# A change to a kernel

A Trainium2 kernel in raw Bass. Each change is traced through the code before it is run; then its result is given, and at the end why.

## The inputs

The reference program's inputs, by name, type and shape:

~~~text
x: float32 [16, 64, 512]
ctx_2048: float32 [16, 1601, 512]
L0_xattn_conv_w: float32 [64, 64]
L0_xattn_conv_b: float32 [64]
L0_xattn_bn_gamma: float32 [64]
L0_xattn_bn_beta: float32 [64]
L0_attn_Wq: float32 [512, 512]
L0_attn_Wk: float32 [512, 512]
L0_attn_Wv: float32 [512, 512]
L0_attn_Wo: float32 [512, 512]
L0_ffn_w1: float32 [2048, 512]
L0_ffn_g1: float32 [512]
L0_ffn_w2: float32 [512, 2048]
L0_ffn_g2: float32 [2048]
L1_xattn_decay: float32 []
L1_xattn_W_in: float32 [512, 512]
L1_xattn_b_in: float32 [512]
L1_xattn_W_out: float32 [512, 512]
L1_xattn_b_out: float32 [512]
L1_xattn_gamma: float32 [512]
L1_xattn_beta: float32 [512]
L1_attn_Wq: float32 [512, 512]
L1_attn_Wk: float32 [128, 512]
L1_attn_Wv: float32 [128, 512]
L1_attn_Wo: float32 [512, 512]
L1_ffn_gate_w: float32 [8, 512]
L1_ffn_gate_b: float32 [8]
L1_ffn_W1: float32 [8, 256, 512]
L1_ffn_W2: float32 [8, 512, 256]
L1_ffn_W3: float32 [8, 256, 512]
L1_ffn_Ws1: float32 [256, 512]
L1_ffn_Ws2: float32 [512, 256]
L1_ffn_Ws3: float32 [256, 512]
~~~

## The kernel

This version passes the check below. Parts that the changes do not touch are left out, as marked.

~~~python
import concourse.bass as bass
from concourse import mybir
from contextlib import ExitStack
F32 = mybir.dt.float32
F32R = mybir.dt.float32r
BF16 = mybir.dt.bfloat16
ALU = mybir.AluOpType
ACT = mybir.ActivationFunctionType
AX = mybir.AxisListType
P = 128
B, T, D = 16, 64, 512
NP = B // 2
KC = D // P
M = 1601
MF = M // P
ML = M - MF * P
# ... lines 17 to 25 left out
    def sb(self, name, shape, dt=F32):
        return self.ctx.enter_context(self.nc.sbuf_tensor(f"{self.name}_{name}", shape, dt))
    def ps(self, name, shape, dt=F32):
        return self.ctx.enter_context(self.nc.psum_tensor(f"{self.name}_{name}", shape, dt))
    def sem(self, name):
        self.sems.append(self.nc.alloc_semaphore(name=f"{self.name}_{name}"))
        return self.sems[-1]
# ... lines 33 to 38 left out
        self.eng, self.sem, self.n = eng, sem, 0
    def link(self, ins):
        self.n += 1
        ins.then_inc(self.sem, 1)
        self.eng.wait_ge(self.sem, self.n)
def bc(ap, *shape):
    return ap.to_broadcast(list(shape))
class Norm:
# ... lines 47 to 77 left out
    def vector_copy(self, nc, dve, p):
        cols = slice(p * P, (p + 1) * P)
        bank = self.ring[p % 2][:].rearrange("p (k n) -> p k n", k=KC)
# ... lines 81 to 111 left out
class Ternary:
    HC, PC = 4096, 1024
# ... lines 114 to 117 left out
        self.src = [w[n].rearrange("p a n -> p (a n)") for n in ("f1", "f2")]
        self.w1, self.w2 = ph.sb("w1", [P, KC, F], BF16), ph.sb("w2", [P, F // P, D], BF16)
        self.sums = ph.sb("sums", [P, 2, 4])
        self.part, self.total = ph.sb("part", [P, 2]), ph.sb("total", [P, 2])
        self.scale = ph.sb("scale", [P, 2, 2])
        self.sign = ph.sb("sign", [P, F // P])
    def scratch(self, ph):
        self.raw = ph.sb("tern_raw", [P, 2, self.HC])
# ... lines 126 to 151 left out
    def all_partitions(self, nc, pool, m):
        pool.wait_ge(self.s_part, m + 1)
        nc.gpsimd.partition_all_reduce(self.total[:, m:m + 1], self.part[:, m:m + 1], P,
                                       bass.bass_isa.ReduceOp.add).then_inc(self.s_tot, 1)
    def set_scale(self, nc, dve, m):
# ... lines 157 to 161 left out
        nc.vector.reciprocal(c[:, 1:2], c[:, 0:1]).then_inc(self.s_sc, 1)
        dve.wait_ge(self.s_sc, 2 * m + 2)
        if m == 1:
# ... lines 165 to 167 left out
            nc.vector.tensor_scalar(self.sign[:], self.sign[:], 1.0, c[:, 1:2], ALU.subtract, ALU.mult).then_inc(self.s_sgn, 1)
            dve.wait_ge(self.s_sgn, 2)
    def clip(self, nc, dve, n):
        i, j = n // 4, n % 4
        out, src = self.piece[:, n % 2, :], self.raw[:, i % 2, j * self.PC:(j + 1) * self.PC]
# ... lines 173 to 183 left out
        nc.vector.tensor_scalar(out, out, -1.0, ROUND, ALU.max, ALU.add).then_inc(self.s_clip, 1)
    def finish(self, nc, act, n):
# ... lines 186 to 189 left out
        nc.scalar.activation(dst[:, c:c + self.PC], self.piece[:, n % 2, :], ACT.Copy, bias=-ROUND).then_inc(self.s_w, 1)
def constants(nc, g):
    ph = Phase(nc, "const")
    made, used = ph.sem("made"), ph.sem("zeroed")
    with nc.Block() as block:
        @block.gpsimd
        def _(pool):
            pool.memset(g.ident[:], 0.0).then_inc(used, 1)
            pool.memset(g.identb[:], 0.0).then_inc(used, 1)
            pool.memset(g.flip[:], 0.0).then_inc(used, 1)
            pool.memset(g.causal[:], 0.0).then_inc(used, 1)
# ... lines 201 to 218 left out
def phase_a(nc, g, w):
    ph = Phase(nc, "a")
    sb, ps, sem = ph.sb, ph.ps, ph.sem
# ... lines 222 to 248 left out
    s_x, s_cw = sem("x"), sem("weights")
# ... lines 250 to 256 left out
    s_en, s_mx, s_exp, s_cws, s_a2p, s_a2 = (sem(n) for n in ("energy", "max", "exp", "cws", "a2_psum", "a2"))
    s_out, s_oc, s_bp, s_bn, s_y, s_xy = (sem(n) for n in ("out_psum", "out_read", "bn_psum", "bn_coef", "y", "x_added"))
# ... lines 259 to 304 left out
    with nc.Block() as block:
        @block.sync
        def _(sp):
# ... lines 308 to 312 left out
            for q in range(NP):
                sp.dma_start(g.X[:, q, :], xv[:, q, :]).then_inc(s_x, 16)
# ... lines 315 to 329 left out
        def _(pool):
            for n, src in enumerate((w["conv_b"], w["bn_gamma"], w["bn_beta"])):
                for h in range(2):
                    pool.dma_start(vec[h * T:(h + 1) * T, n:n + 1], src.rearrange("(c o) -> c o", o=1)).then_inc(s_cw, 16)
            pool.dma_start(vec[:, 3:4], w["decay"].to_broadcast([P, 1])).then_inc(s_d, 16)
# ... lines 335 to 341 left out
            for p in range(NP):
                pool.wait_ge(s_xn, p + 1)
                pool.tensor_tensor(g.X[:, p, :], g.X[:, p, :], xn[:, p % 2, :], ALU.add).then_inc(s_xt, 1)
                pool.tensor_scalar(xt[:, p, :], xn[:, p % 2, :], vec[:, 0:1], None, ALU.subtract).then_inc(s_xt, 1)
            for p in range(NP):
                pool.wait_ge(s_y, p + 1)
                pool.tensor_tensor(g.X[:, p, :], g.X[:, p, :], y[:, p % 2, :], ALU.add).then_inc(s_xy, 1)
            pool.wait_ge(s_xy, NP)
        @block.vector
        def _(dve):
            ch = Chain(dve, s_dch)
            dve.wait_ge(s_x, NP * 16)
            for p in range(NP):
                nc.vector.bn_stats(st[:, p, :], g.X[:, p, :]).then_inc(s_stat, 1)
# ... lines 356 to 359 left out
            nc.vector.tensor_scalar(sd[:], mv[:, :, 1], LN_EPS, None, ALU.add).then_inc(s_stat, 1)
            dve.wait_ge(s_sd, 1)
            ch.link(nc.vector.reciprocal(rstd[:], sd[:]))
            for p in range(NP):
# ... lines 364 to 366 left out
                nc.vector.tensor_scalar(xn[:, p % 2, :], g.X[:, p, :], mv[:, p, 0:1], rstd[:, p:p + 1],
                                        ALU.subtract, ALU.mult).then_inc(s_xn, 1)
# ... lines 369 to 374 left out
            nc.vector.tensor_reduce(g.wtot[:], wrow[:, T - 1:], AX.X, ALU.add).then_inc(s_wr, 1)
# ... lines 376 to 384 left out
            def take_out(p, h):
                dve.wait_ge(s_out, 2 * p + h + 1)
                rows = slice(h * T, (h + 1) * T)
                r = T * (1 - h)
                nc.vector.tensor_tensor(xt[rows, p, :], xt[rows, p, :], out[h][rows, :], ALU.subtract).then_inc(s_oc, 1)
# ... lines 390 to 392 left out
            def soft_max(p):
                dve.wait_ge(s_en, p + 1)
                if p >= 1:
                    dve.wait_ge(s_exp, p)
                nc.vector.tensor_reduce(nmax[:], en[:, 0:M], AX.X, ALU.max, negate=True).then_inc(s_mx, 1)
                dve.wait_ge(s_exp, p + 1)
# ... lines 399 to 402 left out
            def take_a2(p):
                for c in range(5):
                    n = 3 if c < 4 else 1
                    rows = P if c < 4 else ML
                    dve.wait_ge(s_a2p, 5 * p + c + 1)
                    bank = en[:, 512 * c:512 * c + 390] if c < 4 else ring[0][0:ML, 0:130]
# ... lines 409 to 422 left out
            for what in order_of("dve"):
                if what[0] == "T":
                    _, b, c, k = what
# ... lines 426 to 433 left out
            dve.wait_ge(s_oc, 2 * NP)
# ... lines 435 to 439 left out
            nc.vector.tensor_tensor(bn[:, 1:2], bn[:, 1:2], bn[:, 2:3], ALU.add).then_inc(s_bn, 1)
# ... lines 441 to 444 left out
            nc.vector.tensor_scalar(bn[:, 8:9], bn[:, 7:8], LN_EPS, None, ALU.add).then_inc(s_ev, 1)
# ... lines 446 to 449 left out
            nc.vector.tensor_tensor(bn[:, 13:14], vec[:, 2:3], bn[:, 12:13], ALU.subtract).then_inc(s_bn, 1)
# ... lines 451 to 454 left out
        def _(act):
            act.wait_ge(s_stat, 2 * NP + 1)
            nc.scalar.activation(sd[:], sd[:], ACT.Sqrt).then_inc(s_sd, 1)
            for p in range(NP):
                act.wait_ge(s_xnt, p + 1)
                nc.scalar.activation(xnT[:, :, p * P:(p + 1) * P], ring[p % 2][:].rearrange("p (k n) -> p k n", k=KC),
                                     ACT.Copy).then_inc(s_xnc, 1)
            act.wait_ge(s_d, 16)
            nc.scalar.activation(kk[:, 0:1], vec[:, 3:4], ACT.Exp, scale=-1.0).then_inc(s_k, 1)
            n = 0
            for what in order_of("act"):
                if what[0] == "T":
                    _, b, c, k = what
                    act.wait_ge(s_t[0], n + 1)
                    nc.scalar.activation(ctT[:, (4 * b + c) % 2, k, 0:chunk_cols(c)], ring[0][:, 0:chunk_cols(c)],
                                         ACT.Copy).then_inc(s_tc[0], 1)
                    n += 1
                else:
                    p = what[1]
                    act.wait_ge(s_mx, p + 1)
                    if p >= 1:
                        act.wait_ge(s_a2p, 5 * p)
                    nc.scalar.activation(E[:], en[:, 0:M], ACT.Exp, bias=nmax[:, 0:1], accum_out=rsum[:, 0:1])\
                        .then_inc(s_exp, 1)
# ... lines 479 to 487 left out
        def _(pe):
# ... lines 489 to 507 left out
            for s in pe_order():
                if s[0] == "T":
                    _, b, c, k = s
# ... lines 511 to 526 left out
                elif s[0] == "E":
                    _, b, c, k = s
# ... lines 529 to 538 left out
                elif s[0] == "O":
                    _, b, i = s
                    p, h = b // 2, b % 2
                    if i == 0:
                        pe.wait_ge(s_a2, 5 * (p + 1))
                        if p >= 1:
                            pe.wait_ge(s_oc, b - 1)
                            pe.wait_ge(s_ws, b - 1)
                    rows = P if i < MF else ML
# ... lines 548 to 552 left out
                elif s[0] == "A":
                    p = s[1]
                    pe.wait_ge(s_cws, p + 1)
                    for c in range(5):
                        if c == 4:
                            pe.wait_ge(s_tc[0], nt[0])
                        for j in range(3 if c < 4 else 1):
                            rows = P if c < 4 else ML
# ... lines 561 to 568 left out
def phase_b(nc, g, w, tern):
    ph = Phase(nc, "b")
    sb, ps, sem = ph.sb, ph.ps, ph.sem
# ... lines 572 to 587 left out
    s_qv, s_qvc, s_kp, s_kc, s_op = (sem(n) for n in ("qv_psum", "qv", "k_psum", "k", "out_psum"))
    s_sc, s_mx, s_nm, s_exp = sem("scores"), sem("max"), sem("nmax"), sem("exp")
    s_wt, s_wtc, s_av, s_ri, s_at, s_x = sem("wT_psum"), sem("wT"), sem("av_psum"), sem("rinv"), sem("aT"), sem("x")
    U = 2 * EC
    with nc.Block() as block:
        @block.sync
        def _(sp):
# ... lines 595 to 600 left out
        def _(pool):
# ... lines 602 to 604 left out
        def _(dve):
            def add_out(p):
                dve.wait_ge(s_op, p + 1)
                nc.vector.tensor_tensor(g.X[:, p, :], g.X[:, p, :], proj[1][:], ALU.add).then_inc(s_x, 1)
                dve.wait_ge(s_x, p + 1)
                nc.vector.bn_stats(g.st[:, p, :], g.X[:, p, :])
            norm.vector(nc, dve)
            for u in range(NP * U + 2):
# ... lines 613 to 618 left out
                if u < NP * U:
                    dve.wait_ge(s_sc, u + 1)
                    if u >= 4:
                        dve.wait_ge(s_exp, u - 3)
                    nc.vector.tensor_reduce(nmax[:, u % 4:u % 4 + 1], sc[u % 2][:], AX.X, ALU.max, negate=True)\
                        .then_inc(s_mx, 1)
                    dve.wait_ge(s_mx, u + 1)
# ... lines 626 to 628 left out
                if v >= 0:
                    p, h, e = v // U, v % U // EC, v % EC
                    dve.wait_ge(s_exp, v + 1)
                    nc.vector.reciprocal(rinv[:, v % 4:v % 4 + 1], rsum[:, v % 4:v % 4 + 1]).then_inc(s_ri, 1)
# ... lines 633 to 639 left out
            dve.wait_ge(s_x, NP)
        @block.scalar
        def _(act):
            def copy_proj(p):
                act.wait_ge(s_qv, 2 * p + 1)
                nc.scalar.activation(qk[:, p % 2, 0, :], proj[0][:], ACT.Copy).then_inc(s_qvc, 1)
                act.wait_ge(s_kp, p + 1)
                nc.scalar.activation(qk[:, p % 2, 1, :], proj[1][:], ACT.Copy).then_inc(s_kc, 1)
                act.wait_ge(s_qv, 2 * p + 2)
                nc.scalar.activation(vT[:, p % 2].rearrange("p k n -> p (k n)"), proj[0][:], ACT.Copy).then_inc(s_qvc, 1)
            norm.scalar(nc, act)
            copy_proj(0)
            for u in range(NP * U + 1):
                if u < NP * U:
# ... lines 654 to 658 left out
                    nc.scalar.activation(wts[:, u % 2, :], sc[u % 2][:], ACT.Exp, bias=nmax[:, u % 4:u % 4 + 1],
                                         scale=0.25, accum_out=rsum[:, u % 4:u % 4 + 1]).then_inc(s_exp, 1)
# ... lines 661 to 674 left out
        def _(pe):
            norm.tensor(nc, pe)
            xT = norm.xnT
            def project(p):
                tok = slice(p * P, (p + 1) * P)
                for j, n in enumerate("qkv"):
                    if p == 0:
                        pe.wait_ge(s_w[j], 16)
                    if n != "k" and 2 * p + j // 2 >= 1:
                        pe.wait_ge(s_qvc, 2 * p + j // 2)
                    if n == "k" and p >= 1:
                        pe.wait_ge(s_kc, p)
                        if p >= 2:
                            pe.wait_ge(s_x, p - 1)
                    if n != "v":
                        for k in range(KC):
                            last = nc.tensor.matmul(proj[j][:], xT[:, k, tok], wt[n][:, k, :],
                                                    start=(k == 0), stop=(k == KC - 1))
                        last.then_inc(s_qv if n == "q" else s_kp, 1)
                    else:
                        for f in range(KC):
                            for k in range(KC):
                                last = nc.tensor.matmul(proj[0][:, f * P:(f + 1) * P], wt["v"][:, k, f * P:(f + 1) * P],
                                                        xT[:, k, tok], start=(k == 0), stop=(k == KC - 1))
                        last.then_inc(s_qv, 1)
            def project_out(p):
# ... lines 701 to 703 left out
                if p + 1 < NP:
                    pe.wait_ge(s_kc, p + 2)
# ... lines 706 to 709 left out
            def scores(u):
                p, h, e = u // U, u % U // EC, u % EC
                if u % U == 0:
                    pe.wait_ge(s_qvc, 2 * (p + 1))
                    pe.wait_ge(s_kc, p + 1)
                if u >= 2:
                    pe.wait_ge(s_exp, u - 1)
                rows = slice(h * T, (h + 1) * T)
                nc.tensor.matmul(sc[u % 2][:], qk[rows, p % 2, 0, e * P:(e + 1) * P], qk[rows, p % 2, 1, :],
                                 start=True, stop=True).then_inc(s_sc, 1)
            def transposes(u):
                pe.wait_ge(s_exp, u + 1)
# ... lines 722 to 737 left out
            for u in range(NP * U + 1):
                if u + 1 < NP * U:
                    if (u + 1) % U == U // 2 and (u + 1) // U + 1 < NP:
                        project((u + 1) // U + 1)
# ... lines 742 to 750 left out
def phase_c(nc, g, w, tern):
    ph = Phase(nc, "c")
    w1, w2 = tern.w1, tern.w2
    sb, ps, sem = ph.sb, ph.ps, ph.sem
# ... lines 755 to 770 left out
    s_h, s_r, s_h2, s_ss2, s_rms2, s_hq, s_ht, s_hc, s_y, s_x = (
        sem(n) for n in ("h_psum", "relu", "square", "h_sq", "h_rms", "hq", "hqT_psum", "hqT", "y_psum", "x"))
    with nc.Block() as block:
        @block.sync
        def _(sp):
            sp.dma_start(g1[:], w["g1"].to_broadcast([P, D])).then_inc(s_g, 16)
            sp.dma_start(g2[:], w["g2"].to_broadcast([P, F])).then_inc(s_g, 16)
        @block.vector
        def _(dve):
            ch = Chain(dve, s_d)
            V = nc.vector
            def quant_x(p):
                c, r = c1[:, p % 2, :], xr[:, p % 2, :]
                dve.wait_ge(s_rms, p + 1)
                ch.link(V.reciprocal(c[:, 3:4], c[:, 2:3]))
                ch.link(V.scalar_tensor_tensor(r, norm.xn[:, p, :], c[:, 3:4], g1[:], ALU.mult, ALU.mult))
                ch.link(V.tensor_reduce(c[:, 4:5], r, AX.X, ALU.max, apply_absolute_value=True))
                ch.link(V.tensor_scalar(c[:, 4:5], c[:, 4:5], 1e-5, 1.0 / 127.0, ALU.max, ALU.mult))
                ch.link(V.reciprocal(c[:, 5:6], c[:, 4:5]))
                ch.link(V.tensor_scalar(r, r, c[:, 5:6], 127.0, ALU.mult, ALU.min))
                ch.link(V.tensor_scalar(r, r, -128.0, ROUND, ALU.max, ALU.add))
# ... lines 792 to 794 left out
                ch.link(V.tensor_tensor(c[:, 6:7], c[:, 4:5], tern.scale[:, 0, 0:1], ALU.mult))
                V.tensor_scalar(xq[:, p % 2, :], r, ROUND, None, ALU.subtract).then_inc(s_xq, 1)
            def quant_h(p):
# ... lines 798 to 800 left out
                ch.link(V.tensor_tensor_reduce(out=h, in0=h, in1=g2[:], scale=1.0, scalar=0.0, op0=ALU.mult, op1=ALU.max,
                                               accum_out=d[:, 4:5]))
                dve.wait_ge(s_rms2, p + 1)
                ch.link(V.reciprocal(d[:, 3:4], d[:, 2:3]))
                ch.link(V.tensor_scalar(d[:, 4:5], d[:, 4:5], d[:, 3:4], 1e-5, ALU.mult, ALU.max))
                ch.link(V.tensor_scalar(d[:, 4:5], d[:, 4:5], 1.0 / 127.0, None, ALU.mult))
                ch.link(V.reciprocal(d[:, 5:6], d[:, 4:5]))
                ch.link(V.tensor_tensor(d[:, 5:6], d[:, 5:6], d[:, 3:4], ALU.mult))
                ch.link(V.tensor_scalar(h, h, d[:, 5:6], 127.0, ALU.mult, ALU.min))
                ch.link(V.tensor_scalar(h, h, -128.0, ROUND, ALU.max, ALU.add))
                if p >= 2:
                    dve.wait_ge(s_ht, 2 * (p - 1))
                ch.link(V.tensor_tensor(d[:, 6:7], d[:, 4:5], tern.scale[:, 1, 0:1], ALU.mult))
                V.tensor_scalar(hq[:, p % 2, :], h, ROUND, None, ALU.subtract).then_inc(s_hq, 1)
            def add_y(p):
                dve.wait_ge(s_y, p + 1)
                V.scalar_tensor_tensor(g.X[:, p, :], yo[p % 2][:], c2[:, p % 2, 6:7], g.X[:, p, :], ALU.mult, ALU.add)\
                    .then_inc(s_x, 1)
                dve.wait_ge(s_x, p + 1)
                V.bn_stats(g.st[:, p, :], g.X[:, p, :])
# ... lines 821 to 833 left out
            dve.wait_ge(s_x, NP)
        @block.scalar
        def _(act):
            A = nc.scalar
            def square_x(p):
# ... lines 839 to 843 left out
                A.activation(junkx[:], norm.xn[:, p, :], ACT.Square, accum_out=c1[:, p % 2, 0:1]).then_inc(s_ss, 1)
                act.wait_ge(s_ss, p + 1)
                A.activation(c1[:, p % 2, 2:3], c1[:, p % 2, 0:1], ACT.Sqrt, scale=1.0 / D, bias=eps[:, 0:1]).then_inc(s_rms, 1)
            def copy_x(p):
# ... lines 848 to 850 left out
                A.activation(xqT[:, p % 2].rearrange("p k n -> p (k n)"), tr[0][:, 0:512], ACT.Copy).then_inc(s_xc, 1)
            def square_h(p):
                if p >= 2:
                    act.wait_ge(s_hq, p - 1)
                for q in range(4):
                    act.wait_ge(s_h, 4 * p + q + 1)
                    A.activation(hh[:, p % 2, q * 512:(q + 1) * 512], pre[q][:], ACT.Relu, scale=c1[:, p % 2, 6:7])\
                        .then_inc(s_r, 1)
                act.wait_ge(s_r, 4 * (p + 1))
                A.activation(hh[:, p % 2, :], hh[:, p % 2, :], ACT.Square).then_inc(s_h2, 1)
# ... lines 861 to 863 left out
                if p >= 2:
                    act.wait_ge(s_x, p - 1)
                A.activation(junkh[:], hh[:, p % 2, :], ACT.Square, accum_out=c2[:, p % 2, 0:1]).then_inc(s_ss2, 1)
                act.wait_ge(s_ss2, p + 1)
                A.activation(c2[:, p % 2, 2:3], c2[:, p % 2, 0:1], ACT.Sqrt, scale=1.0 / F, bias=eps[:, 0:1]).then_inc(s_rms2, 1)
            def copy_h(p):
                for q in range(2):
# ... lines 871 to 873 left out
                    A.activation(hqT[:, p % 2, 8 * q:8 * q + 8, :].rearrange("p k n -> p (k n)"), tr[1 - q][:],
                                 ACT.Copy).then_inc(s_hc, 1)
# ... lines 876 to 880 left out
            A.activation(g2[:], g2[:], ACT.Abs).then_inc(s_ga, 1)
# ... lines 882 to 893 left out
        def _(pe):
            def first(p):
# ... lines 896 to 900 left out
                for k in range(KC):
                    last = nc.tensor.transpose(tr[0][:, k * P:(k + 1) * P], xq[:, p % 2, k * P:(k + 1) * P], g.identb[:])
# ... lines 903 to 911 left out
            def second(p):
# ... lines 913 to 915 left out
                for q in range(2):
                    for k in range(8):
                        last = nc.tensor.transpose(tr[1 - q][:, k * P:(k + 1) * P],
                                                   hq[:, p % 2, (8 * q + k) * P:(8 * q + k + 1) * P], g.identb[:])
                    last.then_inc(s_ht, 1)
                if p >= 2:
                    pe.wait_ge(s_x, p - 1)
# ... lines 923 to 935 left out
def phase_d(nc, g, w):
    ph = Phase(nc, "d")
    sb, ps, sem = ph.sb, ph.ps, ph.sem
# ... lines 939 to 944 left out
    sm = sb("sm", [B, D])
# ... lines 946 to 957 left out
        sem(n) for n in ("dve_chain", "wsT_psum", "wsT", "sT_psum", "sT", "summary_psum", "summary", "broadcast", "y"))
    s_st, s_sd, s_z, s_xb, s_x = (sem(n) for n in ("stats2", "sd2", "z", "x_beta", "x"))
    with nc.Block() as block:
        @block.sync
        def _(sp):
# ... lines 963 to 965 left out
            sp.dma_start(b_out[:], w["b_out"].to_broadcast([B, D])).then_inc(s_c, 16)
            sp.dma_start(gam[:], w["ln_gamma"].to_broadcast([P, D])).then_inc(s_c, 16)
            sp.dma_start(bet[:], w["ln_beta"].to_broadcast([P, D])).then_inc(s_c, 16)
        @block.gpsimd
        def _(pool):
# ... lines 971 to 978 left out
            for p in range(NP):
                pool.wait_ge(norm.s_xn, p + 1)
                pool.tensor_tensor(g.X[:, p, :], g.X[:, p, :], bet[:], ALU.add).then_inc(s_xb, 1)
        @block.vector
        def _(dve):
            ch = Chain(dve, s_d)
            V = nc.vector
            def add_z(p):
                dve.wait_ge(s_z, p + 1)
                dve.wait_ge(s_xb, p + 1)
                V.scalar_tensor_tensor(g.X[:, p, :], yy[:, p, :], rstd[:, p:p + 1], g.X[:, p, :], ALU.mult, ALU.add)\
                    .then_inc(s_x, 1)
# ... lines 991 to 996 left out
            for k in range(KC):
                V.tensor_scalar(sT[:, k, :], srow[:, k * B:(k + 1) * B], 1.0 / M, bs[:, k:k + 1], ALU.mult, ALU.add)\
                    .then_inc(s_sc, 1)
            dve.wait_ge(s_m, 1)
            V.tensor_tensor(sm[:], small[0:B, :], b_out[:], ALU.add).then_inc(s_mc, 1)
            for p in range(NP):
                dve.wait_ge(s_sb, p + 1)
                dve.wait_ge(norm.s_xn, NP)
                V.tensor_tensor(yy[:, p, :], norm.xn[:, p, :], smb[p % 2][:], ALU.add).then_inc(s_y, 1)
# ... lines 1006 to 1011 left out
            V.tensor_scalar(sd[:], mv[:, :, 1], LN_EPS, None, ALU.add).then_inc(s_st, 1)
            dve.wait_ge(s_sd, 1)
            ch.link(V.reciprocal(rstd[:], sd[:]))
            for p in range(NP):
                V.scalar_tensor_tensor(yy[:, p, :], yy[:, p, :], mv[:, p, 0:1], gam[:], ALU.subtract, ALU.mult).then_inc(s_z, 1)
                if p >= 1:
                    add_z(p - 1)
                if p >= 2:
                    dve.wait_ge(s_x, p - 1)
                    V.bn_stats(g.st[:, p - 2, :], g.X[:, p - 2, :])
            add_z(NP - 1)
            for p in range(NP - 2, NP):
                dve.wait_ge(s_x, p + 1)
                V.bn_stats(g.st[:, p, :], g.X[:, p, :])
        @block.scalar
        def _(act):
# ... lines 1028 to 1031 left out
        def _(pe):
# ... lines 1033 to 1045 left out
                last = nc.tensor.matmul(small[0:B, :], sT[:, e, :], wout[:, e, :], start=(e == 0), stop=(e == KC - 1))
            last.then_inc(s_m, 1)
            pe.wait_ge(s_mc, 1)
            pe.wait_ge(s_sel, 1)
            for p in range(NP):
                if p >= 2:
                    pe.wait_ge(s_y, p - 1)
                nc.tensor.matmul(smb[p % 2][:], sel[:, p * P:(p + 1) * P], sm[:], start=True, stop=True).then_inc(s_sb, 1)
    ph.close()
def phase_e(nc, g, w):
    ph = Phase(nc, "e")
    sb, ps, sem = ph.sb, ph.ps, ph.sem
    wqkv = sb("wqkv", [P, KC, 768])
    wo = sb("wo", [P, KC, D])
    rope = sb("rope", [P, 3, 8])
# ... lines 1061 to 1069 stand in the diff
    mx, sm = sb("mx", [P, 2, 32]), sb("sm", [P, 2, 32])
    pq, pk = ps("q", [P, 512]), ps("kv", [P, 512])
    ring = [ps(f"ring{i}", [P, 512]) for i in range(2)]
    pS = ps("Sp", [P, 4, 512])
# ... lines 1074 to 1083 stand in the diff
        def _(sp):
            sp.dma_start(wqkv[:], w["wqkv"]).then_inc(s_w, 16)
            sp.dma_start(wo[:], w["wo1"]).then_inc(s_wo, 16)
            sp.dma_start(rope[:], w["rope"]).then_inc(s_rope, 16)
        @block.gpsimd
        def _(pool):
            pool.memset(vb[:], 0.0).then_inc(s_z, 1)
            pool.memset(mask2[:], 0.0).then_inc(s_m0, 1)
            pool.wait_ge(s_m0, 1)
            for n in range(8):
                col = mask2[:, n % 2:n % 2 + 1]
                pool.affine_select(out=col, in_=col, compare_op=ALU.is_ge, fill=1.0, base=16 * n - 1,
                                   pattern=[[0, 1]], channel_multiplier=-1).then_inc(s_m, 1)
                pool.wait_ge(s_m, 2 * n + 1)
                pool.affine_select(out=col, in_=col, compare_op=ALU.is_ge, fill=0.0, base=16 * n + 15,
                                   pattern=[[0, 1]], channel_multiplier=-1).then_inc(s_m, 1)
                pool.wait_ge(s_m, 2 * n + 2)
        @block.vector
        def _(dve):
            ch = Chain(dve, s_d)
# ... lines 1104 to 1115 stand in the diff
                        V.tensor_tensor(o[:, :, :, c], x[:, :, :, c],
# ... lines 1117 to 1177 stand in the diff
            A = nc.scalar
            def copy_q(p):
# ... lines 1180 to 1194 stand in the diff
                    act.wait_ge(s_t, 4 * p + r + 1)
                    A.activation(wT[:, i, r, :], ring[r % 2][:], ACT.Copy).then_inc(s_tc, 1)
# ... lines 1197 to 1210 stand in the diff
                        last = nc.tensor.matmul(dst, norm.xnT[:, k, tok], wqkv[:, k, c0:c0 + n],
                                                start=(k == 0), stop=(k == KC - 1))
# ... lines 1213 to 1218 stand in the diff
                    last = nc.tensor.transpose(ring[0][:, j * P:(j + 1) * P], qr[:, p % 2, j * P:(j + 1) * P], g.ident[:])
                last.then_inc(s_qt, 1)
                nc.tensor.transpose(ring[1][:, 0:P], qr[:, p % 2, 512:640], g.ident[:]).then_inc(s_kt, 1)
            def score(p):
                i = p % 2
                pe.wait_ge(s_qc, p + 1)
# ... lines 1225 to 1243 stand in the diff
                        pe.wait_ge((s_qc, s_kc)[r], (p + 2) * (r + 1))
                    for c in range(4):
                        a = S[:, i, r, 2 * c:2 * c + 2, :].rearrange("p a s -> p (a s)")
# ... lines 1247 to 1256 stand in the diff
                if p == 0:
                    pe.wait_ge(s_wo, 16)
                for j in range(4):
                    last = nc.tensor.matmul(pq[:], oT[:, i, j, :], wo[:, j, :], start=(j == 0), stop=(j == 3))
# ... lines 1261 to 1273 stand in the diff
    sb, ps, sem = ph.sb, ph.ps, ph.sem
    NE, NX, IC = 8, 9, 2
    EW = 2 * KC * 256 + IC * D
    raw = sb("raw", [P, 2, EW])
    wh, wl = sb("wh", [P, 2, EW], F32R), sb("wl", [P, 2, EW], F32R)
    graw = sb("graw", [P, KC, NE])
    gh, gl = sb("gh", [P, KC, NE], F32R), sb("gl", [P, KC, NE], F32R)
    gb = sb("gb", [P, NE])
    sc, bi, oh, tt = (sb(n, [P, NP, NE]) for n in ("sc", "bi", "oh", "tt"))
    dw = sb("dw", [P, NP, NX])
    i8 = sb("i8", [P, NE])
    m8 = sb("m8", [P, NP])
    sa = sb("sa", [P, 2, 512])
    hp = sb("hp", [P, 2, 512])
    hh, hl = sb("hh", [P, 2, IC, 512], F32R), sb("hl", [P, 2, IC, 512], F32R)
    pa = [ps(f"a{i}", [P, 512]) for i in range(2)]
    pb = [ps(f"b{i}", [P, 512]) for i in range(2)]
    py = [ps(f"y{i}", [P, 512]) for i in range(4)]
    norm = Norm(ph, g, pa, split=True)
    s_raw = [sem(f"raw{i}") for i in range(2)]
# ... lines 1294 to 1296 left out
    s_a, s_b, s_sa, s_hp, s_hh, s_hl, s_y, s_x = (
        sem(n) for n in ("a_psum", "b_psum", "silu", "product", "h_high", "h_low", "y_psum", "x"))
    NU = NX * 2 * IC
    with nc.Block() as block:
        @block.sync
        def _(sp):
            sp.dma_start(graw[:], w["gate"]).then_inc(s_gw, 16)
            sp.dma_start(gb[:], w["gate_b"].to_broadcast([P, NE])).then_inc(s_gw, 16)
            for e in range(NX):
# ... lines 1306 to 1308 left out
                for src, c in ((w["m1"], 0), (w["m3"], KC * 256), (w["m2"], 2 * KC * 256)):
                    v = src[e].rearrange("p a n -> p (a n)")
                    sp.dma_start(raw[:, e % 2, c:c + v.shape[1]], v).then_inc(s_raw[e % 2], 16)
        @block.vector
        def _(dve):
            ch = Chain(dve, s_d)
            V = nc.vector
            def low_weights(e):
# ... lines 1317 to 1319 left out
                V.tensor_tensor(wl[:, e % 2, :], raw[:, e % 2, :], wh[:, e % 2, :].bitcast(F32), ALU.subtract).then_inc(s_wl, 1)
            def gate():
                def per_tile(ap):
                    return ap.rearrange("p (a o) -> p a o", o=1).to_broadcast([P, NP, NE])
                def per_expert(ap):
                    return ap.rearrange("p (o e) -> p o e", o=1).to_broadcast([P, NP, NE])
# ... lines 1326 to 1330 left out
                ch.link(V.tensor_reduce(m8[:], lg, AX.X, ALU.max))
                V.tensor_tensor(sc[:], lg, per_tile(m8[:]), ALU.subtract).then_inc(s_ls, 1)
                dve.wait_ge(s_le, 1)
                ch.link(V.tensor_reduce(m8[:], sc[:], AX.X, ALU.add))
                ch.link(V.reciprocal(m8[:], m8[:]))
                ch.link(V.tensor_tensor(sc[:], sc[:], per_tile(m8[:]), ALU.mult))
                ch.link(V.tensor_tensor(bi[:], sc[:], per_expert(gb[:]), ALU.add))
                for r in range(2):
                    ch.link(V.tensor_reduce(m8[:], bi[:], AX.X, ALU.max))
                    ch.link(V.tensor_tensor(tt[:], bi[:], per_tile(m8[:]), ALU.is_equal))
                    ch.link(V.tensor_tensor(tt[:], tt[:], per_expert(i8[:]), ALU.mult))
                    ch.link(V.tensor_reduce(m8[:], tt[:], AX.X, ALU.min))
                    ch.link(V.tensor_tensor(oh[:], per_expert(i8[:]), per_tile(m8[:]), ALU.is_equal))
                    if r == 0:
                        ch.link(V.tensor_tensor(dw[:, :, 0:NE], oh[:], sc[:], ALU.mult))
                        ch.link(V.tensor_scalar(tt[:], oh[:], NEG, None, ALU.mult))
                        ch.link(V.tensor_tensor(bi[:], bi[:], tt[:], ALU.add))
                    else:
                        ch.link(V.tensor_tensor(tt[:], oh[:], sc[:], ALU.mult))
                        ch.link(V.tensor_tensor(dw[:, :, 0:NE], dw[:, :, 0:NE], tt[:], ALU.add))
            def add_y(j):
                e, h = j // 2, j % 2
                for t in range(4):
                    p = 4 * h + t
                    dve.wait_ge(s_y, 4 * j + t + 1)
                    V.scalar_tensor_tensor(g.X[:, p, :], py[t][:], dw[:, p, e:e + 1], g.X[:, p, :], ALU.mult, ALU.add)\
                        .then_inc(s_x, 1)
            dve.wait_ge(s_gw, 32)
            dve.wait_ge(s_gh, 1)
            V.tensor_tensor(gl[:], graw[:], gh[:].bitcast(F32), ALU.subtract).then_inc(s_gl, 1)
# ... lines 1361 to 1363 left out
            for u in range(NU):
# ... lines 1365 to 1373 left out
                V.tensor_tensor(hl[:, j % 2, c, :], hp[:, u % 2, :], hh[:, j % 2, c, :].bitcast(F32), ALU.subtract)\
# ... lines 1375 to 1378 left out
            dve.wait_ge(s_x, 8 * NX)
        @block.scalar
        def _(act):
            A = nc.scalar
            def high_weights(e):
# ... lines 1384 to 1386 left out
                A.activation(wh[:, e % 2, :], raw[:, e % 2, :], ACT.Copy).then_inc(s_wh, 1)
            act.wait_ge(s_gw, 32)
            A.activation(gh[:], graw[:], ACT.Copy).then_inc(s_gh, 1)
# ... lines 1390 to 1392 left out
            A.activation(sc[:], sc[:], ACT.Exp).then_inc(s_le, 1)
            for u in range(NU + 1):
                if u < NU:
# ... lines 1396 to 1398 left out
                    A.activation(sa[:, u % 2, :], pa[u % 2][:], ACT.Silu).then_inc(s_sa, 1)
                    if u % 4 == 1 and u // 4 + 1 < NX:
                        high_weights(u // 4 + 1)
                if u >= 1:
# ... lines 1403 to 1407 left out
                    A.activation(hh[:, j % 2, c, :], hp[:, v % 2, :], ACT.Copy).then_inc(s_hh, 1)
        @block.tensor
        def _(pe):
# ... lines 1411 to 1417 left out
            def up(u):
# ... lines 1419 to 1423 left out
                tok = slice(512 * h, 512 * h + 512)
# ... lines 1425 to 1433 left out
            def down(j):
                e, h = j // 2, j % 2
                pe.wait_ge(s_hl, IC * (j + 1))
                for t in range(4):
                    if j >= 1:
                        pe.wait_ge(s_x, 4 * (j - 1) + t + 1)
                    parts = []
                    for c in range(IC):
                        c0 = 2 * KC * 256 + c * D
                        cols = slice(t * P, (t + 1) * P)
# ... lines 1444 to 1448 left out
            for p in range(NP):
                tok = slice(p * P, (p + 1) * P)
# ... lines 1451 to 1489 left out
def store(nc, g, out, done):
    with nc.Block() as block:
        @block.sync
        def _(sp):
            sp.dma_start(out.rearrange("(a b) t n -> (b t) a n", b=2), g.X[:]).then_inc(done, 16)
            sp.wait_ge(done, 16)
def build(nc, w, out):
    with ExitStack() as mem:
        def sb(name, shape, dt=F32):
            return mem.enter_context(nc.sbuf_tensor(name, shape, dt))
        g = Shared()
        g.X = sb("X", [P, NP, D])
        g.ws = sb("ws", [B, D])
        g.ident, g.identb = sb("ident", [P, P]), sb("identb", [P, P], BF16)
        g.st = sb("st", [P, NP, 6])
        g.flip, g.halves = sb("flip", [P, P]), sb("halves", [P, P])
        g.causal, g.ones, g.wtot = sb("causal", [P, T]), sb("ones", [P, 1]), sb("wtot", [P, 1])
# ... lines 1507 to 1534 left out
~~~

## The check

Each version is built for the chip and then run in the instruction-level simulator with its race detector on. The run must end, and the outputs must be finite and agree with the reference within bounds. A version can fail by a data race, a semaphore race, a deadlock, NaN or inf, wrong values, a read of memory that it has not written, or a refusal by the build. The simulator fills memory that was never written with NaN and refuses most reads of bytes that still belong to an earlier tile.

## Change 1, to the kernel above

~~~diff
--- before.py
+++ after.py
@@ -1061,9 +1061,11 @@
     mask2 = sb("mask2", [P, 2])
     qr = sb("qr", [P, 2, 640])
     rt = sb("rt", [P, 640])
+    raw = sb("raw", [P, 2, 768])
+    causb = sb("causb", [P, 8, T], BF16)
     qT = sb("qT", [P, 2, 2, 4, T])
     kb = sb("kb", [P, 2, 2, 2, T])
-    vb = sb("vb", [P, 2, 2, 4, 32])
+    vb = sb("vb", [P, 3, 2, 4, 32])
     S = sb("S", [P, 2, 4, 8, T])
     wT = sb("wT", [P, 2, 4, 512])
     oT = sb("oT", [P, 2, 4, P])
@@ -1074,10 +1076,9 @@
     norm = Norm(ph, g, ring)
     s_w, s_wo, s_rope, s_m0, s_m = sem("wqkv"), sem("wo"), sem("rope"), sem("mask_zero"), sem("mask")
     s_d, s_z = sem("dve_chain"), sem("vb_zero")
-    s_pj, s_pr, s_v, s_qr, s_qt, s_qc = (sem(n) for n in ("proj_psum", "proj_read", "v", "rotated", "qkT_psum", "qkT"))
+    s_pj, s_pq, s_pkv, s_v, s_qr, s_qt, s_qc = (sem(n) for n in ("proj_psum", "q_read", "kv_read", "v", "rotated", "qkT_psum", "qkT"))
     s_kt, s_kc, s_rot = sem("kT_psum"), sem("kT"), sem("rotate_parts")
-    s_S, s_Sr, s_mx, s_sub, s_exp, s_sum, s_nrm = (
-        sem(n) for n in ("S_psum", "S_read", "max", "shifted", "exp", "sums", "weights"))
+    s_cb, s_S, s_sub, s_exp, s_nrm = (sem(n) for n in ("causal_bf16", "S_psum", "shifted", "exp", "weights"))
     s_t, s_tc, s_o, s_oc, s_y, s_x = (sem(n) for n in ("wT_psum", "wT", "out_psum", "out", "y_psum", "x"))
     with nc.Block() as block:
         @block.sync
@@ -1104,12 +1105,12 @@
             V = nc.vector
             def rotate(p):
                 i = p % 2
-                dve.wait_ge(s_pj, 2 * p + 2)
+                dve.wait_ge(s_pkv, p + 1)
                 if p >= 2:
                     dve.wait_ge(s_kt, p - 1)
-                for src, off, n in ((pq[:], 0, 512), (pk[:, 0:128], 512, 128)):
+                for off, n in ((0, 512), (512, 128)):
                     h = n // 16
-                    x = src.rearrange("p (h i c) -> p h i c", i=8, c=2)
+                    x = raw[:, i, off:off + n].rearrange("p (h i c) -> p h i c", i=8, c=2)
                     o = qr[:, i, off:off + n].rearrange("p (h i c) -> p h i c", i=8, c=2)
                     r = rt[:, off:off + n].rearrange("p (h i c) -> p h i c", i=8, c=2)
                     for c in range(2):
@@ -1117,61 +1118,69 @@
                                         rope[:, 0:1, :].to_broadcast([P, h, 8]), ALU.mult).then_inc(s_rot, 1)
                         V.tensor_tensor(r[:, :, :, c], x[:, :, :, 1 - c],
                                         rope[:, 2 - c:3 - c, :].to_broadcast([P, h, 8]), ALU.mult).then_inc(s_rot, 1)
+                v = raw[:, i, 640:768].rearrange("p (r g d) -> p r g d", g=2, d=16)
+                if p >= 3:
+                    dve.wait_ge(s_o, p - 2)
+                for b in range(2):
+                    for gg in range(2):
+                        V.tensor_copy(vb[gg * T:(gg + 1) * T, p % 3, b, :, gg * 16:gg * 16 + 16],
+                                      v[b * T:(b + 1) * T, :, gg, :]).then_inc(s_v, 1)
                 dve.wait_ge(s_rot, 8 * (p + 1))
                 V.tensor_tensor(qr[:, i, :], qr[:, i, :], rt[:], ALU.add).then_inc(s_qr, 1)
-                v = pk[:, 128:256].rearrange("p (r g d) -> p r g d", g=2, d=16)
-                if p >= 2:
-                    dve.wait_ge(s_o, p - 1)
-                for b in range(2):
-                    for gg in range(2):
-                        V.tensor_copy(vb[gg * T:(gg + 1) * T, i, b, :, gg * 16:gg * 16 + 16],
-                                      v[b * T:(b + 1) * T, :, gg, :]).then_inc(s_v, 1)
             def keys(p):
                 i = p % 2
                 dve.wait_ge(s_kt, p + 1)
                 for gg in range(2):
                     V.tensor_scalar(kb[:, i, :, gg, :], ring[1][:, 0:P].rearrange("p (b t) -> p b t", b=2),
                                     mask2[:, gg:gg + 1], None, ALU.mult).then_inc(s_kc, 1)
+            def half(p, h):
+                i, hr = p % 2, slice(2 * h, 2 * h + 2)
+                return (S[:, i, hr].rearrange("p r a s -> p (r a) s"), mx[:, i, 16 * h:16 * h + 16],
+                        sm[:, i, 16 * h:16 * h + 16], pS[:, hr, :].rearrange("p r (a s) -> p (r a) s", s=T))
             def weights(p):
-                i = p % 2
                 if p >= 2:
                     dve.wait_ge(s_t, 4 * (p - 1))
-                for r in range(4):
-                    dve.wait_ge(s_S, 4 * p + r + 1)
-                    V.tensor_tensor(S[:, i, r], pS[:, r, :].rearrange("p (a s) -> p a s", s=T),
-                                    g.causal[:].rearrange("p (o s) -> p o s", o=1).to_broadcast([P, 8, T]), ALU.add)\
-                        .then_inc(s_Sr, 1)
-                dve.wait_ge(s_Sr, 4 * (p + 1))
-                ch.link(V.tensor_reduce(mx[:, i, :], S[:, i].rearrange("p r a s -> p (r a) s"), AX.X, ALU.max))
-                V.tensor_tensor(S[:, i].rearrange("p r a s -> p (r a) s"), S[:, i].rearrange("p r a s -> p (r a) s"),
-                                mx[:, i, :].rearrange("p (a o) -> p a o", o=1).to_broadcast([P, 32, T]), ALU.subtract)\
-                    .then_inc(s_sub, 1)
+                for h in range(2):
+                    Sv, m, _, bank = half(p, h)
+                    dve.wait_ge(s_S, 4 * p + 2 * h + 2)
+                    ch.link(V.tensor_reduce(m, bank, AX.X, ALU.max))
+                    V.tensor_tensor(Sv, bank, m.rearrange("p (a o) -> p a o", o=1).to_broadcast([P, 16, T]), ALU.subtract)\
+                        .then_inc(s_sub, 1)
             def normalise(p):
-                i = p % 2
-                dve.wait_ge(s_exp, p + 1)
-                Sv = S[:, i].rearrange("p r a s -> p (r a) s")
-                ch.link(V.tensor_reduce(sm[:, i, :], Sv, AX.X, ALU.add))
-                ch.link(V.reciprocal(sm[:, i, :], sm[:, i, :]))
-                V.tensor_tensor(Sv, Sv, sm[:, i, :].rearrange("p (a o) -> p a o", o=1).to_broadcast([P, 32, T]), ALU.mult)\
-                    .then_inc(s_nrm, 1)
+                for h in range(2):
+                    Sv, _, z, _ = half(p, h)
+                    dve.wait_ge(s_exp, 2 * p + h + 1)
+                    ch.link(V.tensor_reduce(z, Sv, AX.X, ALU.add))
+                    ch.link(V.reciprocal(z, z))
+                    V.tensor_tensor(Sv, Sv, z.rearrange("p (a o) -> p a o", o=1).to_broadcast([P, 16, T]), ALU.mult)\
+                        .then_inc(s_nrm, 1)
             def add_y(p):
                 dve.wait_ge(s_y, p + 1)
                 V.tensor_tensor(g.X[:, p, :], g.X[:, p, :], pq[:], ALU.add).then_inc(s_x, 1)
                 dve.wait_ge(s_x, p + 1)
                 V.bn_stats(g.st[:, p, :], g.X[:, p, :])
             norm.vector(nc, dve)
+            V.tensor_copy(causb[:], g.causal[:].rearrange("p (o s) -> p o s", o=1).to_broadcast([P, 8, T]))\
+                .then_inc(s_cb, 1)
             dve.wait_ge(s_rope, 16)
             dve.wait_ge(s_z, 1)
             dve.wait_ge(s_m, 16)
             rotate(0)
             keys(0)
-            for p in range(NP):
-                weights(p)
+            rotate(1)
+            weights(0)
+            keys(1)
+            normalise(0)
+            for p in range(NP):
                 if p + 1 < NP:
-                    rotate(p + 1)
-                    keys(p + 1)
-                normalise(p)
+                    weights(p + 1)
+                if p + 2 < NP:
+                    rotate(p + 2)
+                if p + 1 < NP:
+                    normalise(p + 1)
                 add_y(p)
+                if p + 2 < NP:
+                    keys(p + 2)
             dve.wait_ge(s_x, NP)
         @block.scalar
         def _(act):
@@ -1180,15 +1189,30 @@
                 act.wait_ge(s_qt, p + 1)
                 A.activation(qT[:, p % 2].rearrange("p b j t -> p j b t"), ring[0][:].rearrange("p (j b t) -> p j b t", j=4, b=2),
                              ACT.Copy).then_inc(s_qc, 1)
+            def unload(p):
+                act.wait_ge(s_pj, 2 * p + 2)
+                if p >= 2:
+                    act.wait_ge(s_rot, 8 * (p - 1))
+                    act.wait_ge(s_v, 4 * (p - 1))
+                A.activation(raw[:, p % 2, 0:512], pq[:], ACT.Copy).then_inc(s_pq, 1)
+                A.activation(raw[:, p % 2, 512:768], pk[:, 0:256], ACT.Copy).then_inc(s_pkv, 1)
+            def exponentials(p):
+                for h in range(2):
+                    v = S[:, p % 2, 2 * h:2 * h + 2].rearrange("p r a s -> p (r a s)")
+                    act.wait_ge(s_sub, 2 * p + h + 1)
+                    A.activation(v, v, ACT.Exp, scale=0.25).then_inc(s_exp, 1)
             norm.scalar(nc, act)
+            unload(0)
+            unload(1)
             copy_q(0)
+            copy_q(1)
+            exponentials(0)
             for p in range(NP):
                 i = p % 2
-                act.wait_ge(s_sub, p + 1)
-                A.activation(S[:, i].rearrange("p r a s -> p (r a s)"), S[:, i].rearrange("p r a s -> p (r a s)"),
-                             ACT.Exp, scale=0.25).then_inc(s_exp, 1)
                 if p + 1 < NP:
-                    copy_q(p + 1)
+                    exponentials(p + 1)
+                if p + 2 < NP:
+                    unload(p + 2)
                 if p >= 2:
                     act.wait_ge(s_o, p - 1)
                 for r in range(4):
@@ -1197,14 +1221,19 @@
                 act.wait_ge(s_o, p + 1)
                 A.activation(oT[:, i].rearrange("p j (b t) -> p b j t", b=2), pk[:].rearrange("p (b j t) -> p b j t", b=2, j=4),
                              ACT.Copy).then_inc(s_oc, 1)
+                if p + 2 < NP:
+                    copy_q(p + 2)
         @block.tensor
         def _(pe):
             def project(p):
                 if p == 0:
                     pe.wait_ge(s_w, 16)
-                if p >= 2:
-                    pe.wait_ge(s_x, p - 1)
-                    pe.wait_ge(s_oc, p - 1)
+                if p >= 1:
+                    pe.wait_ge(s_pq, p)
+                    pe.wait_ge(s_pkv, p)
+                if p >= 3:
+                    pe.wait_ge(s_x, p - 2)
+                    pe.wait_ge(s_oc, p - 2)
                 tok = slice(p * P, (p + 1) * P)
                 for dst, c0, n in ((pq[:], 0, 512), (pk[:, 0:256], 512, 256)):
                     for k in range(KC):
@@ -1213,6 +1242,9 @@
                     last.then_inc(s_pj, 1)
             def transpose_qk(p):
                 pe.wait_ge(s_qr, p + 1)
+                if p == 1:
+                    pe.wait_ge(s_qc, 1)
+                    pe.wait_ge(s_kc, 2)
                 if p >= 2:
                     pe.wait_ge(s_tc, 4 * (p - 1))
                 for j in range(4):
@@ -1225,19 +1257,22 @@
                 pe.wait_ge(s_kc, 2 * (p + 1))
                 for r in range(4):
                     if p >= 1:
-                        pe.wait_ge(s_Sr, 4 * (p - 1) + r + 1)
+                        pe.wait_ge(s_sub, 2 * (p - 1) + r // 2 + 1)
+                    nc.tensor.matmul(pS[:, r, :], g.identb[:], causb[:].rearrange("p a s -> p (a s)"), start=True, stop=False)
                     rows = slice(32 * r, 32 * r + 32)
                     for b in range(2):
                         for jj in range(2):
                             c = (2 * b + jj) * P
                             last = nc.tensor.matmul(pS[:, r, c:c + P],
                                                     qT[rows, i, b, 2 * jj:2 * jj + 2, :].rearrange("p j t -> p (j t)"),
-                                                    kb[rows, i, b].rearrange("p g t -> p (g t)"), start=True, stop=True)
+                                                    kb[rows, i, b].rearrange("p g t -> p (g t)"), start=False,
+                                                    stop=(b == 1 and jj == 1))
                     last.then_inc(s_S, 1)
             def attend(p):
                 i = p % 2
-                pe.wait_ge(s_nrm, p + 1)
                 for r in range(4):
+                    if r % 2 == 0:
+                        pe.wait_ge(s_nrm, 2 * p + r // 2 + 1)
                     if 4 * p + r >= 2:
                         pe.wait_ge(s_tc, max(4 * p + r - 1, 1))
                     if r < 2 and p + 1 < NP:
@@ -1247,10 +1282,12 @@
                         last = nc.tensor.transpose(ring[r % 2][:, c * P:(c + 1) * P], a, g.ident[:])
                     last.then_inc(s_t, 1)
                 pe.wait_ge(s_tc, 4 * (p + 1))
-                pe.wait_ge(s_v, 4 * min(p + 2, NP))
+                pe.wait_ge(s_v, 4 * (p + 1))
+                pe.wait_ge(s_pkv, min(p + 3, NP))
+                pe.wait_ge(s_pq, min(p + 3, NP))
                 for r in range(4):
                     for b in range(2):
-                        last = nc.tensor.matmul(pk[32 * r:32 * r + 32, 256 * b:256 * b + 256], vb[:, i, b, r, :],
+                        last = nc.tensor.matmul(pk[32 * r:32 * r + 32, 256 * b:256 * b + 256], vb[:, p % 3, b, r, :],
                                                 wT[:, i, r, 256 * b:256 * b + 256], start=True, stop=True)
                 last.then_inc(s_o, 1)
                 pe.wait_ge(s_oc, p + 1)
@@ -1261,13 +1298,19 @@
                 last.then_inc(s_y, 1)
             norm.tensor(nc, pe)
             project(0)
+            project(1)
             transpose_qk(0)
-            for p in range(NP):
-                score(p)
+            pe.wait_ge(s_cb, 1)
+            score(0)
+            transpose_qk(1)
+            for p in range(NP):
                 if p + 1 < NP:
-                    project(p + 1)
-                    transpose_qk(p + 1)
+                    score(p + 1)
+                if p + 2 < NP:
+                    project(p + 2)
                 attend(p)
+                if p + 2 < NP:
+                    transpose_qk(p + 2)
     ph.close()
 def phase_f(nc, g, w):
     ph = Phase(nc, "f")
~~~

### Trace

**Step 1. Inventory of the hunks, all in `phase_e`.**
- Buffers: adds `raw` [P,2,768] fp32 and `causb` [P,8,T] bf16; `vb` grows from 2 to 3 slots.
- Semaphores: `s_pr` becomes `s_pq`/`s_pkv`; `s_Sr`, `s_mx`, `s_sum` go; `s_cb` comes.
- `rotate`: reads `raw` instead of `pq`/`pk`; the V copies use slot `p % 3`.
- `weights`/`normalise`: split in halves over two `pS` banks, with no causal add.
- DVE loop: `weights(p+1)`, `rotate(p+2)`, `normalise(p+1)`, `add_y(p)`, `keys(p+2)`.
- ACT: new `unload` and `exponentials`; `copy_q(p+2)` moves to the end of a trip.
- PE: `project` waits change; `score` seeds the bank with `identb` × `causb`; `attend` waits per half; the order is `score(p+1)`, `project(p+2)`, `attend(p)`, `transpose_qk(p+2)`.

**Step 2. Names, space, operands.** Seven targets meet seven names in the first tuple, and five meet five in the second. Growth is 6144 + 1024 + 1024 = 8192 B per partition; the total cannot be formed from the printed lines. The PSUM tensors remain `pq`, `pk`, two rings and four `pS` banks, eight in all. Each `tensor_tensor` has at most one PSUM input: `bank` with `m` in SBUF. These are legal.

**Step 3. Does the mask seed arrive correctly?** The matmul gives out[m,n] = causb[m,n], bf16 on both operands. It is `start=True` over all 512 columns of bank r, so the bits are cleared and then set. The four fp32 matmuls at `c` = 0, 128, 256, 384 use `start=False` and add once each. `causb` is written by the DVE with `s_cb`, and the PE runs `pe.wait_ge(s_cb, 1)` before `score(0)`. The fill of `g.causal` is in left-out lines, so its exact rounding to bf16 cannot be checked; a large negative finite value would still exponentiate to zero. The layout is right.

**Step 4. Startup: can it hang?** `project(0)` gives `s_pj` 2. ACT `unload(0)` gives `s_pq` = `s_pkv` = 1, and `project(1)` waits for exactly these. `rotate(0)` then gives `s_qr` 1, `transpose_qk(0)` gives `s_qt` 1 and `s_kt` 1, and `copy_q(0)` and `keys(0)` release `score(0)`. ACT reaches `copy_q(0)` only after `unload(1)`, whose `s_pj` 4 comes from `project(1)`, issued before `transpose_qk(0)`. `transpose_qk(1)` needs `s_qr` 2, `s_qc` 1 and `s_kc` 2, all reachable without later PE work. No cycle here.

**Step 5. Trip p = 0.** PE: `score(1)` needs `s_kc` 4, `s_qc` 2 and `s_sub` 1 and 2. The DVE gives them by `weights(0)` and `keys(1)`. `project(2)` needs `s_pq` 2. `attend(0)` needs `s_nrm` 1, 2 and `s_pkv` 3; `unload(2)` follows `exponentials(1)`, which needs `weights(1)`, which needs `score(1)`. All precede `attend(0)`. `add_y(0)` waits `s_y` 1, then `keys(2)` waits `s_kt` 3 from `transpose_qk(2)`, whose `s_qr` 3 was given by `rotate(2)` earlier. The trip closes without a deadlock.

**Step 6. `raw` and `vb` slots.** `unload(2)` rewrites `raw` slot 0 after `s_rot` 8 and `s_v` 4, which are all reads by `rotate(0)`. `rotate` waits only `s_pkv`, though the 512 columns carry `s_pq`; both are ACT instructions, the first issued earlier, and the Trainium skill's PSUM page describes the ScalarE queue as strict FIFO. `rotate(3)` rewrites `vb` slot 0 after `s_o` 1, the last read by `attend(0)`. These slots are guarded.

**Step 7. `qT`, `kb`, `S`, rings.** `copy_q(2)` writes `qT` slot 0 after `s_qt` 3. That transpose is issued after `score(0)` on the PE, and the skill's tensor-engine page says matmuls complete in program order. `keys(2)` has the same cover through `s_kt` 3. `weights(2)` overwrites `S` slot 0 after `s_t` 4. `attend(0)` overwrites the rings after `s_qc` 2 and `s_kc` 4; `transpose_qk(2)` after `s_tc` 4. `score(p)` reuses `pS` bank r after the `s_sub` of that half. No gap appears among them.

**Step 8. Who orders the two users of `pq` across trips?** `attend(p)` writes y(p) into `pq`; `add_y(p)` reads it on the DVE and then gives `s_x` p+1. The y(p+1) matmul must follow `s_x` p+1. The lines before it in `attend` wait on `s_nrm`, `s_tc`, `s_qc`/`s_kc`, `s_v`, `s_pkv`, `s_pq`, `s_oc` and, at p = 0, `s_wo`. None is `s_x`. The only `s_x` wait on the PE is in `project`: `pe.wait_ge(s_x, p - 2)`.

For `attend(1)`, `project(3)` runs first and waits `s_x` 1. This closes trip 1, and the same holds through `attend(5)` with `project(7)` and `s_x` 5.

For `attend(6)` there is no `project(8)`. However, `score(7)` waits `s_kc` 16, given by `keys(7)`, which the DVE issues after `add_y(5)` and its `dve.wait_ge(s_x, p + 1)`. This one closes indirectly.

**Step 9. `attend(7)`.** There is no `score(8)`, no `project(9)` and no `transpose_qk(8)` in trip 6. The DVE's last trips are `weights(7)`, `normalise(7)`, `add_y(6)`, then `add_y(7)`. So `s_nrm` 15 and 16 come before `add_y(6)`. The remaining waits are `s_tc` up to 32, `s_v` 32, `s_pkv` 8, `s_pq` 8 and `s_oc` 8. `s_v` 32 comes from `rotate(7)`, trip 5. `s_tc` and `s_oc` come from ACT, whose own waits in trip 7 are `s_t` and `s_o`, both PE increments; its last DVE wait is `s_sub` 16, given by `weights(7)`, also before `add_y(6)`.

Hence no chain leads from the `add_y(6)` read of `pq[:]` to the y(7) matmul with `start=(j == 0)` into `pq[:]`. In the old order `normalise(7)` came after `add_y(6)`, so `s_nrm` 8 carried this edge. The reordering removed it with nothing put in its place.

**Step 10. Weighing.** Timing probably lets `add_y(6)` finish early, since sixteen transposes and several copies stand between, so values may well be right. The order is nevertheless absent: a write after read on one PSUM bank by PE and DVE. No earlier hang or unwritten read was found. The forecast is that the race detector reports `pq` between `add_y(6)` and the output projection of `attend(7)`.

Verdict before the run: it fails with a data race (chance of passing: 8 in 100).

### Result

The version failed with a data race.

~~~text
PsumBankConflict: PSUM bank conflict (core 0): PE WRITE(e_q) and the earlier DVE READ(e_q) both use PSUM bank 0, partitions 0-31, and nothing orders them: the earlier instruction is DVE instruction #1255 and engine PE is only synchronized with DVE instructions through #1254.
Prior Instruction I-8145 : DVE TensorTensor wait:S[e_y_psum]>=7 out=[dt.float32@X_set+3072:[[4096, 128], [1, 512]]] in=[dt.float32@X_set+3072:[[4096, 128], [1, 512]], dt.float32@e_q_set:[[512, 128], [1, 512]]] op=AluOpType.add  update:S[e_x]++1
Current Instruction I-9056 :  PE Matmult wait:S[e_out]>=8 out=[dt.float32@e_q_set:[[512, 128], [1, 512]]] in=[dt.float32@e_wo_set:[[2048, 128], [1, 512]], dt.float32@e_oT_set+512:[[1024, 128], [1, 128]]] start_tensor_calc=True stop_tensor_calc=False tile_size=(128, 128) tile_position=(0, 0) 
~~~

## Trying a fix

Steps 8 and 9 found this: `S[e_y_psum]>=7` marks the read of `e_q` by `add_y(6)`, DVE instruction #1255, and `S[e_out]>=8` marks the output projection of `attend(7)`. PE is synchronized only through #1254. That projection needs a wait for `s_x` 7.

~~~diff
--- before.py
+++ after.py
@@ -1294,4 +1294,6 @@
                 if p == 0:
                     pe.wait_ge(s_wo, 16)
+                if p >= 1:
+                    pe.wait_ge(s_x, p)
                 for j in range(4):
                     last = nc.tensor.matmul(pq[:], oT[:, i, j, :], wo[:, j, :], start=(j == 0), stop=(j == 3))
~~~

`add_y(p - 1)` raises `s_x` to p after its read of `pq`, so each output projection now follows that read, p = 7 included. No cycle arises: before `add_y(p - 1)` the DVE needs only `score(p)`, `project(p + 1)` and `attend(p - 1)`, all issued earlier on the PE. No buffer grows. The remaining risk is a second fault hidden behind the first, in left-out lines; steps 6 and 7 hold for the slots and rings. Chance of passing: 92 in 100.

The patched version passed the check.

The passing run confirms the missing order was this one; the patched version was not run on a chip. The patch cures the fault: the wait adds order only at p = 7, giving up no valid overlap and no part of the change. The forecast's "the DVE needs only" leaves out `transpose_qk(p)`, for which `keys(p)` waits, and ACT's `s_pkv` and `s_exp`. The transpose is issued earlier on the PE, and the two ACT counts follow from PE and DVE work issued earlier, so no cycle arises.

## Why change 1 failed

The deciding rule, from the message and the Trainium skill's PSUM page, is that two engines' accesses to one bank and quadrant must be ordered. Before the change, `normalise` of a tile followed `add_y` of the previous one, so its `s_nrm` covered the read. The page says hardware does not arbitrate and a colliding read mostly gets wrong data; a late `add_y(6)` could also read y(7). The intervening transposes may often hide it.

The trace in hindsight. Step 9 decided it, and it holds. One detail of step 5 is false: the DVE gives `s_kc` 4 and `s_sub` 1 and 2, but `s_qc` 2 comes from `copy_q(1)` on ACT; its finding of no deadlock stands. Step 3 left the fill of `g.causal` open, as its lines are left out; the patched version keeps the bf16 seed and passes, which settles it for the simulator only. Step 6 rested the `s_pq` half of `raw` on ScalarE's queue being FIFO; the check accepted it, and a chip was not run. The trace named no second fault, and the patched version showed none.

To carry over. When a software pipeline moves a producer step ahead of the previous tile's reader, recheck which semaphore orders that reader before its buffer or PSUM bank is rewritten, and do it for the last trip too, where the guarded prefetch calls that carried the order no longer run.
